# Setup phase of the decoder: weight and constant loads split over several semaphores, with fusing, bias products and scaling rearranged to follow them

A Trainium2 kernel in raw Bass, reviewed for correctness before it was run.

## The reference

~~~python
import numpy as np
import jax
import jax.numpy as jnp
def _softmax(x, axis=-1):
    return jax.nn.softmax(x, axis=axis)
def _gelu(x):
    return jax.nn.gelu(x, approximate=True)
def _silu(x):
    return jax.nn.silu(x)
def _sigmoid(x):
    return jax.nn.sigmoid(x)
def _layernorm(x, axis=-1, eps=1e-05):
    m = jnp.mean(x, axis=axis, keepdims=True)
    v = jnp.var(x, axis=axis, keepdims=True)
    return (x - m) / jnp.sqrt(v + eps)
def _scatter_add(tgt, idx, src, axis=0):
    return tgt.at[idx].add(src)
def _segment_sum(src, seg, n):
    return jax.ops.segment_sum(src, seg, n)
kernel_name = 'mk_decoder_preln_d1_seqx_r4_9754c0'
def setup_inputs(seed: int=0):
    np.random.seed(seed)
    _w = jnp.asarray
    def _rec_inputs():
        import jax
        import jax.numpy as jnp
        _rk = jax.random.key(seed)
        x = -0.0005207 + 1.001 * jax.random.normal(jax.random.fold_in(_rk, 1), (32, 256, 256), jnp.float32)
        _lenS = 256 - jax.random.randint(jax.random.fold_in(_rk, 7), (32,), 0, max(1, 256 // 4) + 1, jnp.int32)
        _lenS2 = 77 - jax.random.randint(jax.random.fold_in(_rk, 8), (32,), 0, max(1, 77 // 4) + 1, jnp.int32)
        _ctx_1024P = jax.random.normal(jax.random.fold_in(_rk, 11), (32, 16, 256), jnp.float32)
        _ctx_1024c = jax.random.dirichlet(jax.random.fold_in(_rk, 511), 0.3 * jnp.ones((16,), jnp.float32), (32, 77))
        _ctx_1024t = jnp.einsum('bsk,bkd->bsd', _ctx_1024c, _ctx_1024P)
        _ctx_1024t = _ctx_1024t * jax.lax.rsqrt(jnp.mean(jnp.square(_ctx_1024t)) + 1e-12) * 0.953939
        ctx_1024 = 4.13588e-05 + 0.999923 * (_ctx_1024t + 0.3 * jax.random.normal(jax.random.fold_in(_rk, 611), (32, 77, 256), jnp.float32))
        return (x, ctx_1024)
    x, ctx_1024 = _rec_inputs()
    def _L0_attn_setup():
        import jax, jax.numpy as jnp
        import numpy as np
        B, T, D = (4, 512, 256)
        NHEAD = 16
        HEAD_DIM = D // NHEAD
        def _rope_cache(seq_len, dim):
            inv_freq = 1.0 / 10000.0 ** (jnp.arange(0, dim, 2, dtype=jnp.float32) / dim)
            t = jnp.arange(seq_len, dtype=jnp.float32)
            freqs = jnp.outer(t, inv_freq)
            return (jnp.cos(freqs), jnp.sin(freqs))
        def _apply_rope(x, cos, sin):
            d2 = x.shape[-1] // 2
            x1, x2 = (x[..., :d2], x[..., d2:])
            cos = cos[None, None]
            sin = sin[None, None]
            return jnp.concatenate([x1 * cos - x2 * sin, x2 * cos + x1 * sin], axis=-1)
        key = jax.random.key(seed)
        ks = jax.random.split(key, 5)
        s = 1.0 / np.sqrt(D)
        x = jax.random.normal(ks[0], (B, T, D), dtype=jnp.float32)
        Wqkv = jax.random.uniform(ks[1], (3 * D, D), jnp.float32, -s, s)
        bqkv = jax.random.uniform(ks[2], (3 * D,), jnp.float32, -s, s)
        Wout = jax.random.uniform(ks[3], (D, D), jnp.float32, -s, s)
        bout = jax.random.uniform(ks[4], (D,), jnp.float32, -s, s)
        return {'x': x, 'Wqkv': Wqkv, 'bqkv': bqkv, 'Wout': Wout, 'bout': bout}
    _L0_attn_all = _L0_attn_setup()
    _L0_attn_in = {k: v for k, v in _L0_attn_all.items() if k in ('Wqkv', 'bqkv', 'Wout', 'bout')}
    del _L0_attn_all
    def _L0_xattn_setup():
        import jax, jax.numpy as jnp
        import numpy as np
        D_MODEL = 256
        N_HEADS = 16
        HEAD_DIM = D_MODEL // N_HEADS
        key = jax.random.key(seed)
        ks = jax.random.split(key, 10)
        B, Lq, Lkv = (4, 128, 512)
        s = 1.0 / np.sqrt(D_MODEL)
        return {'q': jax.random.normal(ks[0], (B, Lq, D_MODEL), jnp.float32), 'kv': jax.random.normal(ks[1], (B, Lkv, D_MODEL), jnp.float32), 'Wq': jax.random.normal(ks[2], (D_MODEL, D_MODEL), jnp.float32) * s, 'bq': jnp.zeros((D_MODEL,), jnp.float32), 'Wk': jax.random.normal(ks[3], (D_MODEL, D_MODEL), jnp.float32) * s, 'bk': jnp.zeros((D_MODEL,), jnp.float32), 'Wv': jax.random.normal(ks[4], (D_MODEL, D_MODEL), jnp.float32) * s, 'bv': jnp.zeros((D_MODEL,), jnp.float32), 'Wo': jax.random.normal(ks[5], (D_MODEL, D_MODEL), jnp.float32) * s, 'bo': jnp.zeros((D_MODEL,), jnp.float32)}
    _L0_xattn_all = _L0_xattn_setup()
    _L0_xattn_in = {k: v for k, v in _L0_xattn_all.items() if k in ('Wq', 'bq', 'Wk', 'bk', 'Wv', 'bv', 'Wo', 'bo')}
    del _L0_xattn_all
    def _L0_ffn_setup():
        import jax, jax.numpy as jnp
        import numpy as np
        NUM_NOD = 6
        MAX_PREV = 5
        NUM_EDGE = 20
        D = 256
        H = 8
        LN_EPS = 1e-06
        def _layernorm(x, g, b):
            mu = jnp.mean(x, axis=-1, keepdims=True)
            var = jnp.mean(jnp.square(x - mu), axis=-1, keepdims=True)
            return (x - mu) * jax.lax.rsqrt(var + LN_EPS) * g + b
        def _mha(q, k, v, wq, wk, wv, wo):
            B, S, d = q.shape
            dh = d // H
            qh = (q @ wq).reshape(B, S, H, dh)
            kh = (k @ wk).reshape(B, S, H, dh)
            vh = (v @ wv).reshape(B, S, H, dh)
            scores = jnp.einsum('bqhd,bkhd->bhqk', qh, kh) / jnp.sqrt(jnp.asarray(dh, q.dtype))
            attn = jax.nn.softmax(scores, axis=-1)
            ctx = jnp.einsum('bhqk,bkhd->bqhd', attn, vh).reshape(B, S, d)
            return ctx @ wo
        key = jax.random.key(seed)
        ks = jax.random.split(key, 12)
        B, S = (8, 256)
        scale = 1.0 / np.sqrt(D)
        return {'inputs': jax.random.normal(ks[0], (B, S, D), jnp.float32), 'ew': jax.random.uniform(ks[1], (NUM_NOD, 3), jnp.float32), 'act_w': jax.random.uniform(ks[2], (NUM_NOD,), jnp.float32), 'We': jax.random.normal(ks[3], (NUM_EDGE, D, D), jnp.float32) * scale, 'be': jnp.zeros((NUM_EDGE, D), jnp.float32), 'Wq': jax.random.normal(ks[4], (NUM_NOD, D, D), jnp.float32) * scale, 'Wk': jax.random.normal(ks[5], (NUM_NOD, D, D), jnp.float32) * scale, 'Wv': jax.random.normal(ks[6], (NUM_NOD, D, D), jnp.float32) * scale, 'Wo': jax.random.normal(ks[7], (NUM_NOD, D, D), jnp.float32) * scale, 'ln_g': jnp.ones((D,), jnp.float32), 'ln_b': jnp.zeros((D,), jnp.float32)}
    _L0_ffn_all = _L0_ffn_setup()
    _L0_ffn_in = {k: v for k, v in _L0_ffn_all.items() if k in ('ew', 'act_w', 'We', 'be', 'Wq', 'Wk', 'Wv', 'Wo', 'ln_g', 'ln_b')}
    del _L0_ffn_all
    return {'x': x, 'ctx_1024': ctx_1024, 'L0_attn_Wqkv': _L0_attn_in['Wqkv'], 'L0_attn_bqkv': _L0_attn_in['bqkv'], 'L0_attn_Wout': _L0_attn_in['Wout'], 'L0_attn_bout': _L0_attn_in['bout'], 'L0_xattn_Wq': _L0_xattn_in['Wq'], 'L0_xattn_bq': _L0_xattn_in['bq'], 'L0_xattn_Wk': _L0_xattn_in['Wk'], 'L0_xattn_bk': _L0_xattn_in['bk'], 'L0_xattn_Wv': _L0_xattn_in['Wv'], 'L0_xattn_bv': _L0_xattn_in['bv'], 'L0_xattn_Wo': _L0_xattn_in['Wo'], 'L0_xattn_bo': _L0_xattn_in['bo'], 'L0_ffn_ew': _L0_ffn_in['ew'], 'L0_ffn_act_w': _L0_ffn_in['act_w'], 'L0_ffn_We': _L0_ffn_in['We'], 'L0_ffn_be': _L0_ffn_in['be'], 'L0_ffn_Wq': _L0_ffn_in['Wq'], 'L0_ffn_Wk': _L0_ffn_in['Wk'], 'L0_ffn_Wv': _L0_ffn_in['Wv'], 'L0_ffn_Wo': _L0_ffn_in['Wo'], 'L0_ffn_ln_g': _L0_ffn_in['ln_g'], 'L0_ffn_ln_b': _L0_ffn_in['ln_b']}
def reference(x, ctx_1024, L0_attn_Wqkv, L0_attn_bqkv, L0_attn_Wout, L0_attn_bout, L0_xattn_Wq, L0_xattn_bq, L0_xattn_Wk, L0_xattn_bk, L0_xattn_Wv, L0_xattn_bv, L0_xattn_Wo, L0_xattn_bo, L0_ffn_ew, L0_ffn_act_w, L0_ffn_We, L0_ffn_be, L0_ffn_Wq, L0_ffn_Wk, L0_ffn_Wv, L0_ffn_Wo, L0_ffn_ln_g, L0_ffn_ln_b):
    import jax
    import jax.numpy as jnp
    def _L0_attn_ref(x, Wqkv, bqkv, Wout, bout):
        import jax, jax.numpy as jnp
        import numpy as np
        B, T, D = (4, 512, 256)
        NHEAD = 16
        HEAD_DIM = D // NHEAD
        def _rope_cache(seq_len, dim):
            inv_freq = 1.0 / 10000.0 ** (jnp.arange(0, dim, 2, dtype=jnp.float32) / dim)
            t = jnp.arange(seq_len, dtype=jnp.float32)
            freqs = jnp.outer(t, inv_freq)
            return (jnp.cos(freqs), jnp.sin(freqs))
        def _apply_rope(x, cos, sin):
            d2 = x.shape[-1] // 2
            x1, x2 = (x[..., :d2], x[..., d2:])
            cos = cos[None, None]
            sin = sin[None, None]
            return jnp.concatenate([x1 * cos - x2 * sin, x2 * cos + x1 * sin], axis=-1)
        b, t, d = x.shape
        qkv = x @ Wqkv.T + bqkv
        qkv = qkv.reshape(b, t, 3, NHEAD, HEAD_DIM).transpose(2, 0, 3, 1, 4)
        q, k, v = (qkv[0], qkv[1], qkv[2])
        cos, sin = _rope_cache(t, HEAD_DIM)
        q = _apply_rope(q, cos, sin)
        k = _apply_rope(k, cos, sin)
        scale = jnp.sqrt(jnp.float32(HEAD_DIM))
        attn = jnp.einsum('bhqd,bhkd->bhqk', q, k) / scale
        attn = jax.nn.softmax(attn, axis=-1)
        out = jnp.einsum('bhqk,bhkd->bhqd', attn, v)
        out = out.transpose(0, 2, 1, 3).reshape(b, t, d)
        return out @ Wout.T + bout
    def _L0_xattn_ref(q, kv, Wq, bq, Wk, bk, Wv, bv, Wo, bo):
        import jax, jax.numpy as jnp
        import numpy as np
        D_MODEL = 256
        N_HEADS = 16
        HEAD_DIM = D_MODEL // N_HEADS
        B, Lq, _ = q.shape
        Lkv = kv.shape[1]
        qh = (q @ Wq.T + bq).reshape(B, Lq, N_HEADS, HEAD_DIM)
        kh = (kv @ Wk.T + bk).reshape(B, Lkv, N_HEADS, HEAD_DIM)
        vh = (kv @ Wv.T + bv).reshape(B, Lkv, N_HEADS, HEAD_DIM)
        scale = 1.0 / np.sqrt(HEAD_DIM).astype(np.float32)
        scores = jnp.einsum('bqhd,bkhd->bhqk', qh, kh) * scale
        attn = jax.nn.softmax(scores, axis=-1)
        ctx = jnp.einsum('bhqk,bkhd->bqhd', attn, vh).reshape(B, Lq, D_MODEL)
        out = ctx @ Wo.T + bo
        return out
    def _L0_ffn_ref(inputs, ew, act_w, We, be, Wq, Wk, Wv, Wo, ln_g, ln_b):
        import jax, jax.numpy as jnp
        import numpy as np
        NUM_NOD = 6
        MAX_PREV = 5
        NUM_EDGE = 20
        D = 256
        H = 8
        LN_EPS = 1e-06
        def _layernorm(x, g, b):
            mu = jnp.mean(x, axis=-1, keepdims=True)
            var = jnp.mean(jnp.square(x - mu), axis=-1, keepdims=True)
            return (x - mu) * jax.lax.rsqrt(var + LN_EPS) * g + b
        def _mha(q, k, v, wq, wk, wv, wo):
            B, S, d = q.shape
            dh = d // H
            qh = (q @ wq).reshape(B, S, H, dh)
            kh = (k @ wk).reshape(B, S, H, dh)
            vh = (v @ wv).reshape(B, S, H, dh)
            scores = jnp.einsum('bqhd,bkhd->bhqk', qh, kh) / jnp.sqrt(jnp.asarray(dh, q.dtype))
            attn = jax.nn.softmax(scores, axis=-1)
            ctx = jnp.einsum('bhqk,bkhd->bqhd', attn, vh).reshape(B, S, d)
            return ctx @ wo
        nodes = {-1: inputs}
        lind = 0
        for c in range(NUM_NOD):
            nsrc = min(c + 1, MAX_PREV)
            snode = c - nsrc
            eq, ek, ev = (lind + nsrc - 1, lind, lind + nsrc // 2)
            in_q, in_k, in_v = (c - 1, snode, snode + nsrc // 2)
            q = ew[c, 0] * (nodes[in_q] @ We[eq] + be[eq])
            k = ew[c, 1] * (nodes[in_k] @ We[ek] + be[ek])
            v = ew[c, 2] * (nodes[in_v] @ We[ev] + be[ev])
            o = _mha(q, k, v, Wq[c], Wk[c], Wv[c], Wo[c])
            nodes[c] = act_w[c] * o + q
            lind += nsrc
        out = nodes[NUM_NOD - 1]
        return _layernorm(out, ln_g, ln_b)
    x = x + _L0_attn_ref(_layernorm(x, axis=-1), L0_attn_Wqkv, L0_attn_bqkv, L0_attn_Wout, L0_attn_bout)
    x = x + _L0_xattn_ref(_layernorm(x, axis=-1), ctx_1024, L0_xattn_Wq, L0_xattn_bq, L0_xattn_Wk, L0_xattn_bk, L0_xattn_Wv, L0_xattn_bv, L0_xattn_Wo, L0_xattn_bo)
    x = x + _L0_ffn_ref(_layernorm(x, axis=-1), L0_ffn_ew, L0_ffn_act_w, L0_ffn_We, L0_ffn_be, L0_ffn_Wq, L0_ffn_Wk, L0_ffn_Wv, L0_ffn_Wo, L0_ffn_ln_g, L0_ffn_ln_b)
    return x
_drawn_inputs = setup_inputs
def setup_inputs(seed=0):
    import zlib
    import numpy as np
    out = dict(_drawn_inputs(seed))
    spreads = {'L0_xattn_bq': (0.0, 0.477),
     'L0_xattn_bk': (0.0, 2.0),
     'L0_xattn_bv': (0.0, 0.1),
     'L0_xattn_bo': (0.0, 0.1),
     'L0_ffn_be': (0.0, 0.1),
     'L0_ffn_ln_g': (1.0, 0.2),
     'L0_ffn_ln_b': (0.0, 0.1)}
    factors = {'L0_attn_Wqkv': 3.259, 'L0_attn_bqkv': 3.138, 'L0_ffn_Wq': 175.386, 'L0_ffn_Wk': 172.989}
    for name, (base, spread) in spreads.items():
        noise = np.random.default_rng([zlib.crc32(name.encode()), seed]).standard_normal(out[name].shape)
        drawn = base * np.exp(spread * noise) if base else spread * noise
        out[name] = jnp.asarray(drawn.astype(out[name].dtype))
    for name, factor in factors.items():
        out[name] = (out[name] * factor).astype(out[name].dtype)
    return out
~~~

## The kernel before

This version passed the check below.

Parts that the change does not touch are left out, as marked.

~~~python
import math
from contextlib import ExitStack
import numpy as np
import concourse.bass as bass
from concourse import mybir
F32 = mybir.dt.float32
F32R = mybir.dt.float32r
ALU = mybir.AluOpType
ACT = mybir.ActivationFunctionType
AX_X = mybir.AxisListType.X
P = 128
B, T, D = 32, 256, 256
TC = 77
TAIL = 78
KC = D // P
QT = T // P
SLOTS = 2
ITERS = B // SLOTS
NODES = 6
MAXPREV = 5
STAGES = 2 + NODES
SELF, CROSS, FFN0 = 0, 1, 2
LAST = STAGES - 1
ROWS = 32
BANKS = 8
EDGES = []
_lead = 0
for _c in range(NODES):
    _n = min(_c + 1, MAXPREV)
    EDGES.append(dict(eq=_lead + _n - 1, ek=_lead, ev=_lead + _n // 2,
                      nq=_c - 1, nk=_c - _n, nv=_c - _n + _n // 2))
    _lead += _n
NEDGE = _lead
# ... lines 34 to 47 left out
def h_consumers(s):
    return [(w.upper(), s, FFN0 + c) for c in range(NODES) for w in "qkv" if EDGES[c]["n" + w] < 0] \
        + [("OUT", s, FFN0)]
def old_scores(s, j):
# ... lines 52 to 77 left out
ORDER = """
# ... lines 79 to 133 left out
def read_order(text):
    plan, ahead, bank = [], [], {}
    for word in text.split():
        name, _, at = word.lstrip("+").partition("@")
        kind = name.rstrip("0123456789.")
        key = (kind,) + tuple(int(n) for n in name[len(kind):].split("."))
        plan.append(key)
        if word[0] == "+":
            ahead.append(key)
        if at:
            bank[key] = tuple(range(int(at), int(at) + (4 if kind in ("S", "ST") else 1)))
    return plan, ahead, bank
PLAN, AHEAD, BANK = read_order(ORDER)
assert all((("LOADX", s) in AHEAD) == (("LOADC", s) in AHEAD) for s in range(SLOTS))
LOADS_AHEAD = [int(("LOADX", s) in AHEAD) - 1 for s in range(SLOTS)]
PLACE = {a: n for n, a in enumerate(PLAN)}
AHEAD_PLACE = {a: n for n, a in enumerate(AHEAD)}
BANK_USERS = [[a for a in PLAN if i in BANK.get(a, ())] for i in range(BANKS)]
def banks_agree():
    for users in BANK_USERS:
        for n, a in enumerate(users):
            prev = users[n - 1]
            gap = (PLACE[a] - PLACE[prev] - 1) % len(PLAN) + 1
            if not shares_bank(a) and any((PLACE[r] - PLACE[prev]) % len(PLAN) >= gap for r in emptied_by(prev)):
                return False
    return True
# ... lines 160 to 168 left out
def make_tally(pieces):
    t = Tally()
    for t.now, a in enumerate(pieces):
# ... lines 172 to 229 left out
        elif k == "FG":
            t.add("out_scaled", (a, "gain"))
            t.add("out_scaled", (a, "shift"))
        elif k == "FX":
            t.add("out_summed", a)
# ... lines 235 to 241 left out
EARLY_HALVES = [a for a in PLAN if a[0] == "NR" and a[2] < FFN0 and a[3] == 0]
TALLY = make_tally(PLAN)
FIRST = make_tally(AHEAD)
# ... lines 245 to 255 left out
def decoder(nc, x, ctx_t, wqkv_t, bqkv, wout_t, bout, wx_t, bx, xbo, ew, act_w, we, we_t, be, be_last,
            wf, wo_f, ln_g, ln_b, cosine, sine, rotate, select_in, stack_ones_in, out):
    ctx = ExitStack()
    with ctx:
        def sb(name, shape, dt=F32, c=ctx):
            return c.enter_context(nc.sbuf_tensor(name, shape, dt))
        w_qkv = sb("w_qkv", [P, KC, 3 * D])
        w_out = sb("w_out", [P, KC, D])
        w_x = sb("w_x", [P, 4, KC, D])
        w_n = sb("w_n", [P, NODES, 5, KC, D])
        b_qkv = sb("b_qkv", [P, 3, KC])
        b_x = sb("b_x", [P, 3, KC])
        b_n = sb("b_n", [P, NODES * 3, KC])
        b_node = sb("b_node", [P, NODES, KC])
        row_out = sb("row_out", [P, 2, D])
        row_last = sb("row_last", [P, D])
        gain = sb("gain", [P, D])
        shift = sb("shift", [P, D])
        cos_t = sb("cos_t", [P, T])
        sin_t = sb("sin_t", [P, T])
        rot = sb("rot", [P, P])
        ident = sb("ident", [P, P])
        ones = sb("ones", [P, ROWS])
        half_ones = sb("half_ones", [P, 48])
        select = sb("select", [P, 2, P], F32R)
        own_half = sb("own_half", [P, 2])
        zeros = sb("zeros", [P, 4, QT])
        minus_half = sb("minus_half", [P, QT])
        eps_in = sb("eps_in", [P, QT])
        eps_last = sb("eps_last", [P, QT])
        v_half = [sb(f"v_half{s}", [P, QT, 8, 48]) for s in range(SLOTS)]
        neg_max = [sb(f"neg_max{s}", [P, KC, QT, P], F32R) for s in range(SLOTS)]
        kx_in = sb("kx_in", [P, KC, TAIL])
        psum = ctx.enter_context(nc.psum_tensor("banks", [P, 8, 512], F32))
        sem = {name: ctx.enter_context(nc.semaphore(name)) for name in TALLY.total}
        with ExitStack() as sc:
            w_head = sb("w_head", [P, 3, NODES, KC, D], c=sc)
            w_edge_t = sb("w_edge_t", [P, NEDGE, KC, D], c=sc)
            be_c = sb("be_c", [P, NEDGE, KC], c=sc)
            ew_c = sb("ew_c", [P, NODES, 3], c=sc)
            aw_c = sb("aw_c", [P, NODES], c=sc)
            be_q = sb("be_q", [P, NODES, KC], c=sc)
            select_f = sb("select_f", [P, 2 * P], c=sc)
            all_ones = sb("all_ones", [P, P], c=sc)
            spread_b = sb("spread_b", [P, 6, P], c=sc)
            consts_v = sc.enter_context(nc.semaphore("consts_v"))
            chain_v = sc.enter_context(nc.semaphore("chain_v"))
            loads = sc.enter_context(nc.semaphore("loads"))
            consts = sc.enter_context(nc.semaphore("consts"))
            fused_ready = sc.enter_context(nc.semaphore("fused_ready"))
            fused_kept = sc.enter_context(nc.semaphore("fused_kept"))
            scaled = sc.enter_context(nc.semaphore("scaled"))
            bias_ready = sc.enter_context(nc.semaphore("bias_ready"))
            bias_kept = sc.enter_context(nc.semaphore("bias_kept"))
            copies = [
                (w_head[:, x_, :, :, :].rearrange("p c k d -> p (c k) d"),
                 wf[x_].rearrange("c (k p) d -> p (c k) d", p=P)) for x_ in range(3)]
            copies += [(w_edge_t[:, e, :, :], we_t[e].rearrange("(k p) d -> p k d", p=P)) for e in range(NEDGE)]
            copies += [(w_n[:, c, 3, :, :], we[EDGES[c]["eq"]].rearrange("(k p) d -> p k d", p=P))
                       for c in range(NODES)]
            copies += [(w_n[:, c, 4, :, :], wo_f[c].rearrange("(k p) d -> p k d", p=P)) for c in range(NODES)]
            copies += [(w_qkv[:, :, :], wqkv_t.rearrange("(k p) d -> p k d", p=P)),
                       (w_out[:, :, :], wout_t.rearrange("(k p) d -> p k d", p=P))]
            copies += [(w_x[:, i, :, :], wx_t[i].rearrange("(k p) d -> p k d", p=P)) for i in range(4)]
            copies += [(b_qkv[:, :, :], bqkv), (b_x[:, :, :], bx), (be_c[:, :, :], be)]
            copies += [(cos_t[:, :], cosine), (sin_t[:, :], sine), (rot[:, :], rotate),
                       (select_f[:, :], select_in.rearrange("p i m -> p (i m)")), (own_half[:, :], stack_ones_in)]
            def every_row(a, n):
                return bass.AP(a.tensor, a.offset, [[0, P], [1, n]])
            copies += [(row_out[:, 0, :], every_row(bout, D)), (row_out[:, 1, :], every_row(xbo, D)),
                       (row_last[:, :], every_row(be_last, D)), (gain[:, :], every_row(ln_g, D)),
                       (shift[:, :], every_row(ln_b, D)),
                       (ew_c[:, :, :].rearrange("p c i -> p (c i)"), every_row(ew, NODES * 3)),
                       (aw_c[:, :], every_row(act_w, NODES))]
            LOADED = 16 * len(copies)
            FUSED = [(c, i) for c in range(NODES) for i in range(3)]
            EDGE_OF = ("eq", "ek", "ev")
            block = sc.enter_context(nc.Block())
            @block.sync
            def _(sp):
                for dst, src in copies[0::2]:
                    sp.dma_start(dst, src).then_inc(loads, 16)
                for name, per_round in TALLY.total.items():
                    sp.sem_inc(sem[name], 2 * per_round - FIRST.total.get(name, 0))
            @block.scalar
            def _(act):
                for dst, src in copies[1::2]:
                    act.dma_start(dst, src).then_inc(loads, 16)
            @block.gpsimd
            def _(pool):
                pool.memset(ident[:, :], 0.0).then_inc(consts, 1)
                pool.wait_ge(consts, 1)
                pool.affine_select(out=ident[:, :], in_=ident[:, :], compare_op=ALU.not_equal, fill=1.0,
                                   base=0, pattern=[[-1, P]], channel_multiplier=1).then_inc(consts, 1)
            @block.tensor
            def _(pe):
                pe.wait_ge(loads, LOADED)
                for n, (c, i) in enumerate(FUSED):
                    if n >= 7:
                        pe.wait_ge(fused_kept, n - 6)
                    e = EDGES[c][EDGE_OF[i]]
                    for m in range(KC):
                        for k in range(KC):
                            last = nc.tensor.matmul(psum[:, n % 7, m * D:(m + 1) * D],
                                                    w_edge_t[:, e, k, m * P:(m + 1) * P],
                                                    w_head[:, i, c, k, :], start=(k == 0), stop=(k == KC - 1))
                    last.then_inc(fused_ready, 1)
                for c, i in FUSED:
                    e = EDGES[c][EDGE_OF[i]]
                    for o in range(KC):
                        col = (3 * c + i) * KC + o
                        for k in range(KC):
                            last = nc.tensor.matmul(psum[:, 7, col:col + 1],
                                                    w_head[:, i, c, k, o * P:(o + 1) * P],
                                                    be_c[:, e, k:k + 1], start=(k == 0), stop=(k == KC - 1))
                last.then_inc(bias_ready, 1)
                pe.wait_ge(bias_kept, 1)
                pe.wait_ge(scaled, 2 * NODES * KC)
                pe.wait_ge(fused_kept, len(FUSED))
                for c in range(NODES):
                    for o in range(KC):
                        for k in range(KC):
                            last = nc.tensor.matmul(psum[:, 0, c * KC + o:c * KC + o + 1],
                                                    w_n[:, c, 4, k, o * P:(o + 1) * P],
                                                    b_n[:, 3 * c + 2, k:k + 1],
                                                    start=(k == 0), stop=(k == KC - 1))
                last.then_inc(bias_ready, 1)
                pe.wait_ge(bias_kept, 2)
                for n, (lo, w) in enumerate(((0, w_out[:, :, :]), (2, w_x[:, 3, :, :]),
                                             (4, w_n[:, NODES - 1, 4, :, :]))):
                    for k in range(KC):
                        last = nc.tensor.matmul(psum[:, 1 + n, 0:D], spread_b[:, lo + k, :], w[:, k, :],
                                                start=(k == 0), stop=(k == KC - 1))
                last.then_inc(bias_ready, 1)
            @block.vector
            def _(dve):
                dve.memset(all_ones[:, :], 1.0).then_inc(consts_v, 1)
                dve.memset(ones[:, :], 1.0).then_inc(consts_v, 1)
                dve.memset(half_ones[:, :], 1.0).then_inc(consts_v, 1)
                dve.memset(minus_half[:, :], -0.5).then_inc(consts_v, 1)
                dve.memset(eps_in[:, :], 1e-5).then_inc(consts_v, 1)
                dve.memset(eps_last[:, :], 1e-6).then_inc(consts_v, 1)
                dve.memset(kx_in[:, :, :], 0.0).then_inc(consts_v, 1)
                dve.memset(zeros[:, :, :], 0.0).then_inc(consts_v, 1)
                for s in range(SLOTS):
                    dve.memset(v_half[s][:, :, :, :], 0.0).then_inc(consts_v, 1)
                    dve.memset(neg_max[s][:, :, :, :].bitcast(F32), 0.0).then_inc(consts_v, 1)
                dve.wait_ge(consts_v, 8 + 2 * SLOTS)
                dve.memset(half_ones[:, 16:32], 0.0).then_inc(consts_v, 1)
                dve.wait_ge(loads, LOADED)
                dve.tensor_copy(select[:, :, :].rearrange("p i m -> p (i m)"),
                                select_f[:, :]).then_inc(chain_v, 1)
                for c in range(NODES):
                    for k in range(KC):
                        dve.tensor_scalar(w_n[:, c, 3, k, :], w_n[:, c, 3, k, :], ew_c[:, c, 0:1], None,
                                          ALU.mult).then_inc(scaled, 1)
                        dve.tensor_scalar(w_n[:, c, 4, k, :], w_n[:, c, 4, k, :], aw_c[:, c:c + 1], None,
                                          ALU.mult).then_inc(scaled, 1)
                for n, (c, i) in enumerate(FUSED):
                    dve.wait_ge(fused_ready, n + 1)
                    dve.tensor_scalar(w_n[:, c, i, :, :].rearrange("p k d -> p (k d)"), psum[:, n % 7, :],
                                      ew_c[:, c, i:i + 1], None, ALU.mult).then_inc(fused_kept, 1)
                dve.wait_ge(bias_ready, 1)
                dve.tensor_tensor(b_n[:, :, :],
                                  psum[:, 7, 0:NODES * 3 * KC].rearrange("p (n k) -> p n k", k=KC),
                                  ew_c[:, :, :].rearrange("p c i -> p (c i)").unsqueeze(2)
                                  .to_broadcast([P, NODES * 3, KC]), ALU.mult).then_inc(bias_kept, 1)
                for c in range(NODES):
                    dve.tensor_scalar(be_q[:, c, :], be_c[:, EDGES[c]["eq"], :], ew_c[:, c, 0:1], None,
                                      ALU.mult).then_inc(chain_v, 1)
                dve.wait_ge(bias_kept, 1)
                dve.wait_ge(consts_v, 9 + 2 * SLOTS)
                for n, col in enumerate([b_qkv[:, 2, k:k + 1] for k in range(KC)]
                                        + [b_x[:, 2, k:k + 1] for k in range(KC)]
                                        + [b_n[:, 3 * NODES - 1, k:k + 1] for k in range(KC)]):
                    ins = dve.tensor_scalar(spread_b[:, n, :], all_ones[:, :], col, None, ALU.mult)
                    if n == 5:
                        ins.then_inc(bias_kept, 1)
                dve.tensor_scalar(row_last[:, :], row_last[:, :], ew_c[:, NODES - 1, 0:1], None,
                                  ALU.mult).then_inc(chain_v, 1)
                dve.wait_ge(chain_v, NODES + 2)
                dve.wait_ge(bias_ready, 2)
                dve.tensor_tensor(b_node[:, :, :],
                                  psum[:, 0, 0:NODES * KC].rearrange("p (n k) -> p n k", k=KC),
                                  be_q[:, :, :], ALU.add).then_inc(chain_v, 1)
                dve.wait_ge(bias_ready, 3)
                for n, row in enumerate((row_out[:, 0, :], row_out[:, 1, :], row_last[:, :])):
                    dve.tensor_tensor(row, psum[:, 1 + n, 0:D], row, ALU.add).then_inc(chain_v, 1)
                dve.wait_ge(chain_v, NODES + 6)
        x_next = sb("x_next", [P, QT, D])
        x_tok = [sb(f"x_tok{s}", [P, QT, D]) for s in range(SLOTS)]
        n_tok = [sb(f"n_tok{s}", [P, QT, D]) for s in range(SLOTS)]
        h_t = [sb(f"h_t{s}", [P, KC, T]) for s in range(SLOTS)]
        node_t = [sb(f"node_t{s}", [P, 4, KC, T]) for s in range(SLOTS)]
        c_t = [sb(f"c_t{s}", [P, KC, TC]) for s in range(SLOTS)]
        q_parts = [sb(f"q_parts{s}", [P, 2, KC, T], F32R) for s in range(SLOTS)]
        k_parts = [sb(f"k_parts{s}", [P, 4, KC, T], F32R) for s in range(SLOTS)]
        kx_parts = [sb(f"kx_parts{s}", [P, 4, KC, TAIL], F32R) for s in range(SLOTS)]
        v_full = [sb(f"v_full{s}", [P, QT, D]) for s in range(SLOTS)]
        probs = [sb(f"probs{s}", [P, 2, 4, QT, T]) for s in range(SLOTS)]
        ctx_t_sb = [sb(f"context_t{s}", [P, KC, T]) for s in range(SLOTS)]
        row_max = [sb(f"row_max{s}", [P, 4, 4, QT]) for s in range(SLOTS)]
        max_rows = [sb(f"max_rows{s}", [P, KC, T], F32R) for s in range(SLOTS)]
        stats6 = [sb(f"stats{s}", [P, 4, QT, 6]) for s in range(SLOTS)]
        stats_seen = [sb(f"stats_seen{s}", [P, 1]) for s in range(SLOTS)]
# ... lines 461 to 471 left out
        def count(place_, name, key):
            it, a = place_
            if it is None:
                past = (name, key) in FIRST.at and FIRST.place[name, key] <= AHEAD_PLACE[a]
                return 2 * TALLY.total[name] - FIRST.total.get(name, 0) + (FIRST.at[name, key] if past else 0)
            return TALLY.total[name] * (1 + (TALLY.place[name, key] <= PLACE[a])) + TALLY.at[name, key]
        def reached(place_, name, *keys):
            most = max(count(place_, name, key) for key in keys)
            return most if place_[0] is None else place_[0] * TALLY.total[name] + most
        def done(ins, name, key, by=1):
            raised[name] = raised.get(name, 0) + by
# ... lines 483 to 489 left out
        def node_input(s, j, which):
            if j < FFN0 or EDGES[j - FFN0]["n" + which] < 0:
                return h_t[s]
            return node_t[s][:, min(EDGES[j - FFN0]["n" + which], 3), :, :]
        def key_parts(s, j):
            if j >= FFN0:
                return k_parts[s], 2 * (j % 2)
            return (kx_parts if j == CROSS else k_parts)[s], 0
        def proj_bias(k, j, d):
            i = "QKV".index(k)
            return b_x[:, i, d:d + 1] if j == CROSS else b_n[:, 3 * (j - FFN0) + i, d:d + 1]
        def sync_step(sp, it, a):
            at = (it, a)
            k, s = a[:2]
            i = (ITERS - 1 if it is None else it) * SLOTS + s
            if k == "LOADX":
                sp.wait_ge(sem["bias_added"], reached(at, "bias_added", ("XB", 1 - s, SELF)))
                sp.dma_start(x_next[:, :, :], x[i].rearrange("(q p) d -> p q d", p=P)
                             ).then_inc(sem[f"x_loaded{s}"], 16)
            elif k == "LOADC":
                sp.wait_ge(sem["proj_ready"], reached(at, "proj_ready", ("K", s, CROSS), ("V", s, CROSS)))
                sp.dma_start(c_t[s][:, :, :], ctx_t[i].rearrange("(k p) t -> p k t", p=P)
                             ).then_inc(sem[f"c_loaded{s}"], 16)
            elif k == "STORE":
                sp.wait_ge(sem["out_summed"], reached(at, "out_summed", ("FX", s)))
                sp.dma_start(out[it * SLOTS + s].rearrange("(q p) d -> p q d", p=P),
                             x_tok[s][:, :, :]).then_inc(sem[f"stored{s}"], 16)
        def gpsimd_step(pool, it, a):
            at = (it, a)
            k, s = a[:2]
            j = a[2] if len(a) > 2 else LAST
            if k == "LNP":
                n = min(j, 3)
# ... lines 523 to 529 left out
            elif k == "XB":
# ... lines 531 to 533 left out
                done(pool.tensor_tensor(x_tok[s][:, :, :], (x_next if j == SELF else x_tok[s])[:, :, :],
                                        row_out[:, j:j + 1, :].to_broadcast([P, QT, D]), ALU.add), "bias_added", a)
            elif k in ("QC", "KC"):
                pool.wait_ge(sem["rope_in_kept"], reached(at, "rope_in_kept", (k[0] + "I", s, SELF)))
                old = ("KS", 1 - s, SELF) if k == "QC" else ("QS", s, SELF)
                pool.wait_ge(sem["rope_sum"], reached(at, "rope_sum", old))
                done(pool.tensor_tensor(rope_c[:, :, :], halves(rope_in[s]),
                                        cos_t[:, :].unsqueeze(1).to_broadcast([P, KC, T]), ALU.mult), "rope_cos", a)
            elif k == "NM":
                g = a[3]
# ... lines 544 to 552 left out
            elif k == "FG":
                pool.wait_ge(sem["layer_normed"], reached(at, "layer_normed", ("LNN", s, LAST)))
                done(pool.tensor_tensor(n_out[s], n_out[s], gain[:, :].unsqueeze(1).to_broadcast([P, QT, D]),
                                        ALU.mult), "out_scaled", (a, "gain"))
                pool.wait_ge(sem["out_scaled"], reached(at, "out_scaled", (a, "gain")))
                done(pool.tensor_tensor(n_out[s], n_out[s], shift[:, :].unsqueeze(1).to_broadcast([P, QT, D]),
                                        ALU.add), "out_scaled", (a, "shift"))
        def scalar_step(act, it, a):
            at = (it, a)
            k, s = a[:2]
            j = a[2] if len(a) > 2 else LAST
            if k == "TRE":
                act.wait_ge(sem["proj_ready"], reached(at, "proj_ready", ("TR", s, j),
                                                       *(h_consumers(s) if j == SELF else ())))
                done(act.activation(h_t[s][:, :, :], both_of(("TR", s, j)), ACT.Copy), "h_kept", a)
            elif k in ("QI", "KI") and j == SELF:
# ... lines 569 to 573 left out
                for d in range(KC):
                    last = act.activation(rope_in[s][:, d, :], bank_of((k[0], s, j))[:, d * T:(d + 1) * T],
                                          ACT.Identity, bias=b_qkv[:, i, d:d + 1])
                done(last, "rope_in_kept", a)
            elif k == "KI":
# ... lines 579 to 589 left out
            elif k == "KH" and j < FFN0:
# ... lines 591 to 597 left out
                for e in range(2):
                    last = act.activation(parts[:, 2 * e, :, :], source[:, :, :], ACT.Copy,
                                          scale=own_half[:, e:e + 1])
                done(last, "high_kept", a)
            elif k in ("QH", "KH"):
# ... lines 603 to 656 left out
        def vector_step(dve, it, a):
            at = (it, a)
            k, s = a[:2]
            j = a[2] if len(a) > 2 else LAST
            n = min(j, 3)
            norm_source = x_next if j == SELF else n_out[s] if j == LAST else x_tok[s]
# ... lines 663 to 676 left out
            elif k == "LNN":
# ... lines 678 to 681 left out
                for q in range(QT):
                    last = dve.tensor_scalar(target[:, q, :], norm_source[:, q, :], moments[s][:, n, q, 0:1],
                                             inv_std[s][:, n, q:q + 1], ALU.subtract, ALU.mult)
                done(last, "layer_normed", a)
            elif k in ("QS", "KS"):
# ... lines 687 to 690 left out
                done(dve.tensor_tensor(rope_s[:, :, :], both_of((k[0] + "R", s, j)),
                                       sin_t[:, :].unsqueeze(1).to_broadcast([P, KC, T]), ALU.mult), "rope_sin", a)
                dve.wait_ge(sem["rope_sin"], reached(at, "rope_sin", a))
                dve.wait_ge(sem["rope_cos"], reached(at, "rope_cos", (k[0] + "C", s, j)))
# ... lines 695 to 699 left out
            elif k == "KL" and j < FFN0:
                dve.wait_ge(sem["high_kept"], reached(at, "high_kept", ("KH", s, j)))
                parts, source = (k_parts[s], rope_s) if j == SELF else (kx_parts[s], kx_in)
                for e in range(2):
                    last = dve.scalar_tensor_tensor(parts[:, 2 * e + 1, :, :], source[:, :, :], own_half[:, e:e + 1],
                                                    parts[:, 2 * e, :, :].bitcast(F32), op0=ALU.mult,
                                                    op1=ALU.subtract)
                done(last, "low_kept", a)
# ... lines 708 to 722 left out
            elif k == "NR":
# ... lines 724 to 727 left out
                if a in EARLY_HALVES:
                    product = early_product[:, :]
                    dve.wait_ge(sem["normalized"], reached(at, "normalized", EARLY_HALVES[EARLY_HALVES.index(a) - 1]))
                done(dve.tensor_tensor(product, bank[:, T:2 * T], inverse, ALU.mult), "newton_in", (a, "product"))
                done(dve.tensor_tensor(inverse, bank[:, 0:T], inverse, ALU.mult), "newton_in", (a, "context"))
                dve.wait_ge(sem["newton_in"], reached(at, "newton_in", (a, "context")))
                done(dve.scalar_tensor_tensor(inverse, product, 2.0, inverse, op0=ALU.subtract, op1=ALU.mult,
                                              reverse0=True), "normalized", a)
            elif k == "XA":
# ... lines 737 to 740 left out
            elif k == "FA":
                dve.wait_ge(sem["proj_ready"], reached(at, "proj_ready", ("OUT", s, LAST)))
                done(dve.tensor_tensor(n_out[s], both_of(("OUT", s, LAST)),
                                       row_last[:, :].unsqueeze(1).to_broadcast([P, QT, D]), ALU.add), "last_biased", a)
            elif k == "FX":
                dve.wait_ge(sem["out_scaled"], reached(at, "out_scaled", (("FG", s), "shift")))
                done(dve.tensor_tensor(x_tok[s][:, :, :], n_out[s], x_tok[s][:, :, :], ALU.add), "out_summed", a)
        def matmul(bank_ap, lhs, rhs, start, stop, **kw):
            return nc.tensor.matmul(bank_ap, lhs, rhs, start=start, stop=stop, **kw)
        def banks_emptied(at, a):
            events = []
            for i in BANK[a]:
                n = BANK_USERS[i].index(a) - 1
                while at[0] is None and n >= 0 and BANK_USERS[i][n] not in AHEAD_PLACE:
                    n -= 1
                if at[0] is None and n < 0:
                    continue
                old = BANK_USERS[i][n]
                k, j = old[0], old[2]
                if k == "S":
                    events.append(("max_taken", emptied_by(old)[BANK[old].index(i) // 2]))
                elif k == "ST":
                    events.append(("exp_done", emptied_by(old)[BANK[old].index(i) // 2]))
                elif k == "PV":
                    events.append(("normalized", emptied_by(old)[0]))
                elif k == "TR":
                    events.append(("h_kept", emptied_by(old)[0]))
                elif k == "V":
                    events.append(("values_kept", emptied_by(old)[0]))
                elif k in ("Q", "K") and j == SELF:
                    events.append(("rope_in_kept", emptied_by(old)[0]))
                elif (k, j) == ("K", CROSS):
                    events.append(("kx_in_kept", emptied_by(old)[0]))
                elif k in ("Q", "K"):
                    events.append(("low_kept", emptied_by(old)[0]))
                elif k in ("QR", "KR"):
                    events.append(("rope_sum", emptied_by(old)[0]))
                elif k == "MT":
                    events.append(("max_rows_kept", emptied_by(old)[0]))
                elif k == "OUT":
                    events.append(("residual_added" if j < FFN0 else "node_kept" if j < LAST else "last_biased",
                                   emptied_by(old)[0]))
            return events
        def wait_for(pe, at, a, *inputs):
            events = list(inputs)
            if a in BANK and not shares_bank(a):
                events += banks_emptied(at, a)
            for name in dict.fromkeys(name for name, _ in events):
                pe.wait_ge(sem[name], reached(at, name, *[key for n, key in events if n == name]))
        def node_kept(s, j, which):
            if j <= CROSS or EDGES[j - FFN0]["n" + which] < 0:
                return "h_kept", ("TRE", s, min(j, FFN0))
            return "node_kept", ("NE", s, FFN0 + EDGES[j - FFN0]["n" + which])
        def tensor_step(pe, it, a):
            at = (it, a)
            k, s = a[:2]
            j = a[2] if len(a) > 2 else LAST
            if k == "TR":
                wait_for(pe, at, a, ("layer_normed", ("LNN", s, j)))
                for d in range(KC):
                    for q in range(QT):
# ... lines 802 to 804 left out
            elif k in ("Q", "K"):
                i = "QK".index(k)
                w = (w_qkv[:, :, i * D:(i + 1) * D] if j == SELF else w_x[:, i, :, :] if j == CROSS
                     else w_n[:, j - FFN0, i, :, :])
                if (k, j) == ("K", CROSS):
                    wait_for(pe, at, a, (f"c_loaded{s}", ("LOADC", s)))
                    src, width = c_t[s], TC
                else:
                    wait_for(pe, at, a, node_kept(s, j, k.lower()))
                    src, width = node_input(s, j, k.lower()), T
                for d in range(KC):
                    for c in range(KC):
                        last = matmul(bank_of(a)[:, d * T:d * T + width], w[:, c, d * P:(d + 1) * P],
                                      src[:, c, 0:width], c == 0, c == KC - 1)
                done(last, "proj_ready", a)
            elif k in ("QR", "KR"):
                wait_for(pe, at, a, ("rope_in_kept", (k[0] + "I", s, j)))
                done(matmul(bank_of(a), rot[:, :], rope_in[s][:, :, :].rearrange("p k t -> p (k t)"), True, True),
                     "proj_ready", a)
            elif k == "V":
                if j == CROSS:
                    wait_for(pe, at, a, (f"c_loaded{s}", ("LOADC", s)))
                    src, tiles = c_t[s], [(0, TC)]
                else:
                    wait_for(pe, at, a, node_kept(s, j, "v"))
                    src, tiles = node_input(s, j, "v"), [(q * P, P) for q in range(QT)]
                w = (w_qkv[:, :, 2 * D:3 * D] if j == SELF else w_x[:, 2, :, :] if j == CROSS
                     else w_n[:, j - FFN0, 2, :, :])
                for q, (t0, n) in enumerate(tiles):
                    for c in range(KC):
                        last = matmul(bank_of(a)[0:n, q * D:(q + 1) * D], src[:, c, t0:t0 + n], w[:, c, :],
                                      c == 0, c == KC - 1)
                done(last, "proj_ready", a)
            elif k == "S":
                x, e = place(j, a[3])
                wait_for(pe, at, a, ("low_kept", ("QL", s, j)), ("low_kept", ("KL", s, j)))
                parts, first = key_parts(s, j)
                first += 2 * e
# ... lines 843 to 852 left out
            elif k == "MT":
                u = a[3]
                wait_for(pe, at, a, *[("max_split", (("NM", s, j, g), "low"))
                                      for g in range(groups(j)) if place(j, g)[0] == u])
                for q in range(QT):
# ... lines 858 to 860 left out
            elif k == "ST":
                x, e = place(j, a[3])
                wait_for(pe, at, a, ("max_rows_kept", ("MR", s, j, x)))
                parts, first = key_parts(s, j)
                first += 2 * e
# ... lines 866 to 878 left out
            elif k == "PV":
# ... lines 880 to 882 left out
                m = P if j != CROSS else TC
                wait_for(pe, at, a, ("exp_done", ("EX", s, j, g, 0)), ("exp_done", ("EX", s, j, g, 1)),
                         ("values_kept", ("VE", s, j)))
                for what in range(2):
# ... lines 887 to 898 left out
            elif k == "OUT":
                wait_for(pe, at, a, *[("normalized", ("NR", s, j, x)) for x in range(KC)],
                         *([node_kept(s, j, "q")] if j >= FFN0 else []))
                if j < FFN0:
                    w = w_out[:, :, :] if j == SELF else w_x[:, 3, :, :]
                    for q in range(QT):
                        for c in range(KC):
                            last = matmul(bank_of(a)[:, q * D:(q + 1) * D], ctx_t_sb[s][:, c, q * P:(q + 1) * P],
                                          w[:, c, :], c == 0, c == KC - 1)
                else:
                    node = node_input(s, j, "q")
                    pairs = [(w_n[:, j - FFN0, 3, :, :], node), (w_n[:, j - FFN0, 4, :, :], ctx_t_sb[s])]
                    for d in range(KC):
                        for i, (w, src) in enumerate(pairs):
# ... lines 913 to 918 left out
        with nc.Block() as block:
            @block.sync
            def _(sp):
                for a in AHEAD:
                    sync_step(sp, None, a)
                for s in range(SLOTS):
                    if ("LOADX", s) in AHEAD:
                        sp.wait_ge(sem[f"x_loaded{s}"], 2 * 16)
                        sp.wait_ge(sem[f"c_loaded{s}"], 2 * 16)
            @block.gpsimd
            def _(pool):
# ... lines 930 to 940 left out
            @block.tensor
            def _(pe):
                for a in AHEAD:
                    tensor_step(pe, None, a)
# ... lines 945 to 947 left out
        @block.sync
        def _(sp):
            with sp.Fori(0, ITERS) as it:
                for a in PLAN:
                    sync_step(sp, it, a)
            for s in range(SLOTS):
                sp.wait_ge(sem[f"stored{s}"], (ITERS + 2) * 16)
                sp.wait_ge(sem[f"x_loaded{s}"], (ITERS + 2) * 16)
                sp.wait_ge(sem[f"c_loaded{s}"], (ITERS + 2) * 16)
        @block.gpsimd
        def _(pool):
# ... lines 959 to 971 left out
        @block.tensor
        def _(pe):
            with pe.Fori(0, ITERS) as it:
                for a in PLAN:
                    tensor_step(pe, it, a)
def kernel(**inputs):
# ... lines 978 to 1027 left out
    for name, a in t.items():
        a = np.ascontiguousarray(a)
        arrays[f"in_{name}"] = a
        args.append(nc.dram_tensor(f"in_{name}", a.shape, mybir.dt.from_np(a.dtype), kind="ExternalInput").ap())
    args.append(nc.dram_tensor("out_y", (B, T, D), F32, kind="ExternalOutput").ap())
# ... lines 1033 to 1036 left out
~~~

## The change

The setup used to hold TensorE and VectorE until every weight and constant had landed. The new version orders the loads by first use and gives them separate semaphores: a small first group, one group per FFN node, and the rest. Fusing edge and head weights for a node can then start as soon as that node's data is present. Unused edge matrices are no longer loaded, each bias product follows its fused product, and VectorE scales the late weights in the middle of the fusing loop.

~~~diff
--- before.py
+++ after.py
@@ -299,59 +299,68 @@
             all_ones = sb("all_ones", [P, P], c=sc)
             spread_b = sb("spread_b", [P, 6, P], c=sc)
             consts_v = sc.enter_context(nc.semaphore("consts_v"))
             chain_v = sc.enter_context(nc.semaphore("chain_v"))
-            loads = sc.enter_context(nc.semaphore("loads"))
+            first_loaded = sc.enter_context(nc.semaphore("first_loaded"))
+            node_loaded = [sc.enter_context(nc.semaphore(f"node_loaded{c}")) for c in range(NODES)]
+            rest_loaded = sc.enter_context(nc.semaphore("rest_loaded"))
             consts = sc.enter_context(nc.semaphore("consts"))
             fused_ready = sc.enter_context(nc.semaphore("fused_ready"))
             fused_kept = sc.enter_context(nc.semaphore("fused_kept"))
             scaled = sc.enter_context(nc.semaphore("scaled"))
             bias_ready = sc.enter_context(nc.semaphore("bias_ready"))
             bias_kept = sc.enter_context(nc.semaphore("bias_kept"))
-            copies = [
-                (w_head[:, x_, :, :, :].rearrange("p c k d -> p (c k) d"),
-                 wf[x_].rearrange("c (k p) d -> p (c k) d", p=P)) for x_ in range(3)]
-            copies += [(w_edge_t[:, e, :, :], we_t[e].rearrange("(k p) d -> p k d", p=P)) for e in range(NEDGE)]
-            copies += [(w_n[:, c, 3, :, :], we[EDGES[c]["eq"]].rearrange("(k p) d -> p k d", p=P))
-                       for c in range(NODES)]
-            copies += [(w_n[:, c, 4, :, :], wo_f[c].rearrange("(k p) d -> p k d", p=P)) for c in range(NODES)]
-            copies += [(w_qkv[:, :, :], wqkv_t.rearrange("(k p) d -> p k d", p=P)),
-                       (w_out[:, :, :], wout_t.rearrange("(k p) d -> p k d", p=P))]
-            copies += [(w_x[:, i, :, :], wx_t[i].rearrange("(k p) d -> p k d", p=P)) for i in range(4)]
-            copies += [(b_qkv[:, :, :], bqkv), (b_x[:, :, :], bx), (be_c[:, :, :], be)]
-            copies += [(cos_t[:, :], cosine), (sin_t[:, :], sine), (rot[:, :], rotate),
-                       (select_f[:, :], select_in.rearrange("p i m -> p (i m)")), (own_half[:, :], stack_ones_in)]
             def every_row(a, n):
                 return bass.AP(a.tensor, a.offset, [[0, P], [1, n]])
-            copies += [(row_out[:, 0, :], every_row(bout, D)), (row_out[:, 1, :], every_row(xbo, D)),
-                       (row_last[:, :], every_row(be_last, D)), (gain[:, :], every_row(ln_g, D)),
-                       (shift[:, :], every_row(ln_b, D)),
-                       (ew_c[:, :, :].rearrange("p c i -> p (c i)"), every_row(ew, NODES * 3)),
-                       (aw_c[:, :], every_row(act_w, NODES))]
-            LOADED = 16 * len(copies)
             FUSED = [(c, i) for c in range(NODES) for i in range(3)]
             EDGE_OF = ("eq", "ek", "ev")
+            first_copies = [
+                (ew_c[:, :, :].rearrange("p c i -> p (c i)"), every_row(ew, NODES * 3)),
+                (aw_c[:, :], every_row(act_w, NODES)), (be_c[:, :, :], be),
+                (select_f[:, :], select_in.rearrange("p i m -> p (i m)"))]
+            node_copies = []
+            for c in range(NODES):
+                edges = sorted({EDGES[c][name] for name in EDGE_OF})
+                node_copies.append(
+                    [(w_edge_t[:, e, :, :], we_t[e].rearrange("(k p) d -> p k d", p=P)) for e in edges]
+                    + [(w_head[:, i, c, :, :], wf[i, c].rearrange("(k p) d -> p k d", p=P)) for i in range(3)])
+            rest_copies = [(w_n[:, c, 3, :, :], we[EDGES[c]["eq"]].rearrange("(k p) d -> p k d", p=P))
+                           for c in range(NODES)]
+            rest_copies += [(w_n[:, c, 4, :, :], wo_f[c].rearrange("(k p) d -> p k d", p=P)) for c in range(NODES)]
+            rest_copies += [(w_qkv[:, :, :], wqkv_t.rearrange("(k p) d -> p k d", p=P)),
+                            (w_out[:, :, :], wout_t.rearrange("(k p) d -> p k d", p=P))]
+            rest_copies += [(w_x[:, i, :, :], wx_t[i].rearrange("(k p) d -> p k d", p=P)) for i in range(4)]
+            rest_copies += [(b_qkv[:, :, :], bqkv), (b_x[:, :, :], bx), (cos_t[:, :], cosine), (sin_t[:, :], sine),
+                            (rot[:, :], rotate), (own_half[:, :], stack_ones_in)]
+            rest_copies += [(row_out[:, 0, :], every_row(bout, D)), (row_out[:, 1, :], every_row(xbo, D)),
+                            (row_last[:, :], every_row(be_last, D)), (gain[:, :], every_row(ln_g, D)),
+                            (shift[:, :], every_row(ln_b, D))]
+            copies = [(dst, src, first_loaded) for dst, src in first_copies]
+            copies += [(dst, src, node_loaded[c]) for c in range(NODES) for dst, src in node_copies[c]]
+            copies += [(dst, src, rest_loaded) for dst, src in rest_copies]
             block = sc.enter_context(nc.Block())
             @block.sync
             def _(sp):
-                for dst, src in copies[0::2]:
-                    sp.dma_start(dst, src).then_inc(loads, 16)
+                for dst, src, loaded in copies[0::2]:
+                    sp.dma_start(dst, src).then_inc(loaded, 16)
                 for name, per_round in TALLY.total.items():
                     sp.sem_inc(sem[name], 2 * per_round - FIRST.total.get(name, 0))
             @block.scalar
             def _(act):
-                for dst, src in copies[1::2]:
-                    act.dma_start(dst, src).then_inc(loads, 16)
+                for dst, src, loaded in copies[1::2]:
+                    act.dma_start(dst, src).then_inc(loaded, 16)
             @block.gpsimd
             def _(pool):
                 pool.memset(ident[:, :], 0.0).then_inc(consts, 1)
                 pool.wait_ge(consts, 1)
                 pool.affine_select(out=ident[:, :], in_=ident[:, :], compare_op=ALU.not_equal, fill=1.0,
                                    base=0, pattern=[[-1, P]], channel_multiplier=1).then_inc(consts, 1)
             @block.tensor
             def _(pe):
-                pe.wait_ge(loads, LOADED)
+                pe.wait_ge(first_loaded, 16 * len(first_copies))
                 for n, (c, i) in enumerate(FUSED):
+                    if i == 0:
+                        pe.wait_ge(node_loaded[c], 16 * len(node_copies[c]))
                     if n >= 7:
                         pe.wait_ge(fused_kept, n - 6)
                     e = EDGES[c][EDGE_OF[i]]
                     for m in range(KC):
@@ -359,10 +368,8 @@
                             last = nc.tensor.matmul(psum[:, n % 7, m * D:(m + 1) * D],
                                                     w_edge_t[:, e, k, m * P:(m + 1) * P],
                                                     w_head[:, i, c, k, :], start=(k == 0), stop=(k == KC - 1))
                     last.then_inc(fused_ready, 1)
-                for c, i in FUSED:
-                    e = EDGES[c][EDGE_OF[i]]
                     for o in range(KC):
                         col = (3 * c + i) * KC + o
                         for k in range(KC):
                             last = nc.tensor.matmul(psum[:, 7, col:col + 1],
@@ -401,18 +408,20 @@
                     dve.memset(v_half[s][:, :, :, :], 0.0).then_inc(consts_v, 1)
                     dve.memset(neg_max[s][:, :, :, :].bitcast(F32), 0.0).then_inc(consts_v, 1)
                 dve.wait_ge(consts_v, 8 + 2 * SLOTS)
                 dve.memset(half_ones[:, 16:32], 0.0).then_inc(consts_v, 1)
-                dve.wait_ge(loads, LOADED)
+                dve.wait_ge(first_loaded, 16 * len(first_copies))
                 dve.tensor_copy(select[:, :, :].rearrange("p i m -> p (i m)"),
                                 select_f[:, :]).then_inc(chain_v, 1)
-                for c in range(NODES):
-                    for k in range(KC):
-                        dve.tensor_scalar(w_n[:, c, 3, k, :], w_n[:, c, 3, k, :], ew_c[:, c, 0:1], None,
-                                          ALU.mult).then_inc(scaled, 1)
-                        dve.tensor_scalar(w_n[:, c, 4, k, :], w_n[:, c, 4, k, :], aw_c[:, c:c + 1], None,
-                                          ALU.mult).then_inc(scaled, 1)
                 for n, (c, i) in enumerate(FUSED):
+                    if n == 12:
+                        dve.wait_ge(rest_loaded, 16 * len(rest_copies))
+                        for b in range(NODES):
+                            for k in range(KC):
+                                dve.tensor_scalar(w_n[:, b, 3, k, :], w_n[:, b, 3, k, :], ew_c[:, b, 0:1], None,
+                                                  ALU.mult).then_inc(scaled, 1)
+                                dve.tensor_scalar(w_n[:, b, 4, k, :], w_n[:, b, 4, k, :], aw_c[:, b:b + 1], None,
+                                                  ALU.mult).then_inc(scaled, 1)
                     dve.wait_ge(fused_ready, n + 1)
                     dve.tensor_scalar(w_n[:, c, i, :, :].rearrange("p k d -> p (k d)"), psum[:, n % 7, :],
                                       ew_c[:, c, i:i + 1], None, ALU.mult).then_inc(fused_kept, 1)
                 dve.wait_ge(bias_ready, 1)
~~~

## The check

The check is the build for the chip, then a run in the instruction-level simulator with its race detector on. The run must end, and the outputs must be finite and agree with the reference within bounds. The ways it can end:

A. it passes
B. a data race: two accesses to the same memory (SBUF, PSUM or DRAM) that nothing orders, a PSUM bank conflict among them
C. a semaphore race: a wait that different increments can meet, or an increment or clear that is not ordered with a wait and can change what the wait sees
D. deadlock or hang: instructions wait on each other for ever, whether the build finds the cycle, the simulator stops, or the run times out
E. NaN or inf turns up in an output or on the way
F. wrong values: finite, but they differ from the reference by more than the check allows
G. a read of memory that was never written or still holds another tile's data, or an access out of bounds
H. the build refuses the kernel: no space, an operand or instruction that the hardware rules do not allow, or a check of the builder such as low-precision accumulation
I. the chip stops the program with an error

## The review, before the run

**Load coverage, the largest risk.** `EDGES` gives these (eq, ek, ev): node 0 (0,0,0), node 1 (2,1,2), node 2 (5,3,4), node 3 (9,6,8), node 4 (14,10,12), node 5 (19,15,17).
- The per-node sets hold 1, 2, 3, 3, 3 and 3 edges, and no edge belongs to two nodes. `node_loaded[c]` therefore covers every `w_edge_t[:, e, ...]` that node c reads.
- The three `w_head[:, i, c, :, :]` copies ride on the same semaphore. `wf[i, c]` is a D×D matrix, and its `(k p) d -> p k d` layout matches the old `c (k p) d` form.
- Edges 7, 11, 13, 16 and 18 are not loaded, and no shown line reads them.

**Counts.** There are 4 first copies, 4 to 6 per node, and 29 in the rest.
- Every wait is for 16 × the length of its own list, so only the full set of completions meets it. No partial total is used, although SP and ACT both feed each semaphore.
- `copies` carries the semaphore with each entry, so the even/odd split loses none.

**TensorE reads.** `be_c` is in the first group, and TensorE waits for `first_loaded`.
- `w_n[:, c, 4]`, `w_out` and `w_x[:, 3]` belong to the rest, which TensorE never waits for directly.
- It does wait with `pe.wait_ge(scaled, 2 * NODES * KC)`, which is 24. All 24 increments come from VectorE instructions behind `dve.wait_ge(rest_loaded, ...)`, so the order is transitive.

**VectorE reads.** `select_f`, `ew_c`, `aw_c` and `be_c` are in the first group. `b_qkv`, `b_x`, `row_out` and `row_last` are read after the loop, past the wait at n = 12. The rest DMAs fill `w_n[..., 3]` and `w_n[..., 4]` while VectorE writes indices 0 to 2, so the bytes are disjoint.

**Main phase.** ACT, GpSimd and TensorE use `own_half`, `gain`, `cos_t`, `rot` and `w_qkv` only after the setup block ends. The old version relied on that same block end for engines that had no load wait. VectorE has consumed `rest_loaded` and TensorE every `node_loaded` before it, so reusing the space of `w_head` and `w_edge_t` stays ordered.

**PSUM.** Fused products rotate over banks 0–6, and product n waits for `fused_kept >= n - 6`, which protects the bank used by n − 7.
- The interleaved bias columns go only to bank 7. VectorE first reads it after `bias_ready` reaches 1, raised by the last bias matmul of the loop.
- Each column is a complete start/stop pair before the next start, so clearing the bank's written-bits harms no open group.
- Bank 0 is reused only after `fused_kept` reaches 18.

**Deadlock.** At n = 12 VectorE waits for `rest_loaded`, which depends only on DMAs, with 12 products already kept. TensorE's largest need inside the loop is 17 − 6 = 11. `chain_v` still totals 1 + 6 + 1 before the wait for `NODES + 2`.

**Python names.** The scaling loop uses `b`, so `c` and `i` of the fusing loop survive. `EDGE_OF` and `every_row` are defined before use. The seven extra semaphores are few against the 256 on the core, of which some are reserved.

**Least trusted place.** The skipped edge slots stay unwritten, and later buffers reuse that space. Any buffer over them that the main phase read only partly initialised would formerly have held finite weights there, and would now hold never-written bytes; either read is outcome G.
- By allocation order, slot 7 falls near `k_parts1`, 11 near `kx_parts1`, 13 near `v_full1`, and 16 and 18 in `probs0`.
- `kx_parts` is written whole from `kx_in`, which is zeroed. `k_parts` is written in whole halves.
- `v_full` is filled on all partitions by the FFN stages, and cross PV uses `m = TC`.
- `probs1` already lay mostly past the written setup space in the version that passed, and slot 0 runs the same code.

Numerics do not change, because the same products are formed with the same operands.

Chances: A 93%, B 2%, C 1%, D 1%, E 1%, F 0.5%, G 0.5%, H 0.7%, I 0.3%.

Forecast: A.

## The result

The version passed the check. It also gave the right result on a Trainium2 chip.

## Why

**Loads against their readers.** Each DMA in `copies` names its own semaphore, and every wait asks for 16 times the length of the whole list behind that semaphore. There are 4 first copies, then 4, 5, 6, 6, 6 and 6 for the nodes, and 29 for the rest. No wait can pass on part of its group, whichever of SP and ACT issued the copies.

The tempting slip is to keep one `loads` semaphore and wait for partial totals. The Trainium skill page "DMA: Bandwidth & Descriptors" says that a transfer's increments arrive engine by engine, so later transfers can fill the count while an earlier one is still landing. That variant was not run.

**What a node's group must contain.** `edges = sorted({EDGES[c][name] for name in EDGE_OF})` draws on the same three names that TensorE indexes with `EDGES[c][EDGE_OF[i]]`. The wait sits at `if i == 0`, and `FUSED` runs through i = 0, 1, 2 within each node, so one wait covers three products. Edges 7, 11, 13, 16 and 18 are never indexed by that lookup. Listing only `eq` would have left node 1's edge 1, for example, unwritten when it was read.

**TensorE and the late weights.** TensorE has no wait on `rest_loaded`, yet it reads `w_n[:, c, 4, ...]`, `w_out` and `w_x[:, 3]`. The order comes through VectorE. `dve.wait_ge(rest_loaded, 16 * len(rest_copies))` precedes all 24 increments of `scaled`, and `pe.wait_ge(scaled, 2 * NODES * KC)` asks for exactly 24. Scaling part of the weights ahead of that wait would have let VectorE read and write `w_n` before its loads had landed.

**Progress at n = 12.** VectorE stops here for DMAs only, with 12 products kept. TensorE's largest wait inside the loop is `fused_kept >= 11`, for n = 17, so within the loop it needs no product that VectorE keeps after the stop. The DMAs depend on neither engine.

**The inner loop's name.** The scaling loop runs over `b`. Had it run over `c`, the name would be 5 on leaving it. The product at n = 12, which is node 4 with i = 0, would then have gone to `w_n[:, 5, 0, ...]`, and node 4's fused query weight would have stayed unwritten. This too was not run.

**PSUM.** Fused products use `n % 7`, so banks 0 to 6, and bias columns use bank 7. VectorE empties banks 0 to 6 while TensorE fills bank 7, so the two do not meet. VectorE first reads bank 7 after `bias_ready` reaches 1, which the last bias matmul of the loop raises. `last.then_inc(fused_ready, 1)` stands before the bias loop reassigns `last`, so it marks the end of the fused product.

Each bias column is a complete start/stop pair. By the Trainium skill page "PSUM — Partial Sum Buffer", a start clears status bits over the bank and leaves data alone, so finished columns survive.

**The end of setup.** Every load semaphore is consumed by VectorE or TensorE before the block closes, so the buffers that reuse the space of `w_head` and `w_edge_t` come after all loads. The version before relied on the same block end for engines without a load wait, and it passed.

**What is not settled.** The pass shows that no NaN from the five unloaded edge slots reached an output. Nor did a read of those never-written bytes end the run (G). No timing is shown, so nothing says how much the earlier start gains.

## On a chip

On the chip a transfer's engines finish independently (the DMA skill page), so a wait for part of a group's count would not show which transfers had landed; the code waits for full counts. The stated result adds that this version gave the right result on a Trainium2 chip, which still does not cover every arrival order.

## The review in hindsight

The forecast was right. The deciding step was pairing each late reader with the semaphore that now covers it, above all the indirect one: "All 24 increments come from VectorE instructions behind `dve.wait_ge(rest_loaded, ...)`, so the order is transitive." The remark that the wait at n = 12 "depends only on DMAs" closed the hang; the count there (12 products kept against a largest need of 11) shows besides that TensorE can finish its loop while VectorE waits.

The review also worked the edge sets out in numbers and followed the unloaded slots into the buffers that later take their place. The declared sizes, laid out in declaration order, bear out its placement of slots 7, 11, 13, 16 and 18. That risk was rightly named least trusted, since it lies outside the changed code. The check of the name `b` was brief but correct.

## What to carry to other kernels

When one load semaphore is split into groups, list every reader of every loaded buffer and name the wait, direct or through another engine, that now stands before it. Give each group its own semaphore and wait for its full count. When a wait is moved into the middle of a producer-consumer loop, ask first whether what it waits for depends on the other engine, and compare what has been released at that point with the most the other engine can ask for. When loads are dropped, look also at the buffers that later reuse the unwritten space.
